# A change to a kernel

A Trainium2 kernel in raw Bass. Each change is traced through the code before it is run; then its result is given, and at the end why.

## The inputs

From the reference program:

~~~python
kernel_name = 'mk_gnn_resnorm_d4_gnn_r16_3f6014'
~~~

The reference program's inputs, by name, type and shape:

~~~text
x: float32 [1875, 256]
src: int32 [60000]
dst: int32 [60000]
edge_type_2: int32 [60000]
edge_type_8: int32 [60000]
L0_gnn_conv_weights: float32 [8, 4, 256, 64]
L0_gnn_attn_l: float32 [8, 4, 64]
L0_gnn_attn_r: float32 [8, 4, 64]
L0_gnn_h_bias: float32 [256]
L1_gnn_W_rel: float32 [2, 256, 256]
L1_gnn_b_rel: float32 [2, 256]
L1_gnn_W_ih: float32 [1024, 256]
L1_gnn_b_ih: float32 [1024]
L1_gnn_b_hh: float32 [1024]
L1_gnn_W1: float32 [128, 256]
L1_gnn_b1: float32 [128]
L1_gnn_W2: float32 [128, 128]
L1_gnn_b2: float32 [128]
L1_gnn_W3: float32 [256, 128]
L1_gnn_b3: float32 [256]
L2_gnn_W_proj1: float32 [256, 256]
L2_gnn_b_proj1: float32 [256]
L2_gnn_W_l1: float32 [256, 256]
L2_gnn_b_l1: float32 [256]
L2_gnn_W_r1: float32 [256, 256]
L2_gnn_W_proj2: float32 [256, 256]
L2_gnn_b_proj2: float32 [256]
L2_gnn_W_l2: float32 [256, 256]
L2_gnn_b_l2: float32 [256]
L2_gnn_W_r2: float32 [256, 256]
L3_gnn_weight: float32 [256, 256]
L3_gnn_attn_l: float32 [4, 64]
L3_gnn_attn_r: float32 [4, 64]
~~~

## The kernel

This version passes the check below. Parts that the changes do not touch are left out, as marked.

~~~python
import concourse.bass as bass
from concourse import mybir
from contextlib import ExitStack
F32 = mybir.dt.float32
F16 = mybir.dt.float16
BF16 = mybir.dt.bfloat16
I32 = mybir.dt.int32
SP, DVE, PE = mybir.EngineType.SP, mybir.EngineType.DVE, mybir.EngineType.PE
U16 = mybir.dt.uint16
ALU = mybir.AluOpType
ACT = mybir.ActivationFunctionType
AX = mybir.AxisListType
N = 1875
E = 60000
D = 256
P = 128
NT = -(-N // P)
NP = NT * P
NLAST = N - (NT - 1) * P
H = 4
HD = D // H
R8 = 8
R2 = 2
GR = 4
EP = GR * P * P
TILES = -(-E // P)
WIN = 16
WINS = -(-N // WIN)
NW = WINS * WIN
STEPS = E // P + WINS
SH = NT
KW = WIN * SH
PAD_DST = 2047
BIG = 1e30
EPS = 1e-5
Q = 4 * P
FW = D + H
PG = 4
NG = P // PG
AU = 32
AS = 8
A_N = (STEPS - AS) // AU
TABS_AT = 14
SC = -(-STEPS // P)
SFULL = SC - 1
GTAIL = -(-(STEPS - SFULL * P) // PG)
KOW = PG * SC * P
assert SFULL * P <= 512 and PG * P <= 512 and PG * SC * 3 * H <= 512
GB = 7
NGB = TILES // GB
assert NGB * GB == TILES and NGB % 2 == 1
BATCH = 16 * GB
N_IT = (NGB - 3) // 2
LINKS = 5 + 4 * N_IT + 4
LINE = 4
RSTEPS = E // P + NT
RB = 4
RBLK = -(-TILES // RB)
RRING = 32
NRB = RRING // RB
RG = 8
RGRP = -(-RSTEPS // RG)
ORING = 3
RSTRIDE = -(-RSTEPS // (2 * LINE)) * 2 * LINE
assert NT <= RRING - RB and RRING % RB == 0 and RG == 2 * RB
GROUPS = [(t, min(t + 4, NT)) for t in range(0, NT, 4)]
CW = NW // 4
CN = 3 * P
NC = NP // CN
CQ = -(-NW // NC)
STRIDE = -(-STEPS // LINE) * LINE
A_SLO, A_KEY, A_DJ, A_IDX, A_WS, A_WI, A_IOT = (STRIDE * i for i in range(7))
A_SEL = 7 * STRIDE
A_F = A_SEL + GR * STEPS
A_SUM = A_F + 4 * Q
A_DG = A_SUM + H * STEPS
A_BIG = A_DG + Q
A_W0 = A_BIG
A_XT0 = A_W0 + 2 * R8 * D
A_FS = A_XT0 + 2 * NP
A_IE = A_DG
A_RING = A_BIG
A_KO = A_RING + 2 * GB * FW
A_OHT = A_KO + 2048
A_ERW = A_OHT + 2048
A_ERS = A_ERW + WINS * 3 * H // 2
A_OH = A_OHT
A_SK = A_OH + AS * (P // 2 + KW)
A_EV = A_ERS
A_ET = A_KO
A_SELT = A_ET + 2 * 4 * P
A_S = A_BIG
A_FA = A_S + H * Q
A_BA = A_FA + H * Q
A_FL = A_BA + H * Q
A_ROW = A_FL + 4 * Q
A_OR = 2 * NP
A_TB = A_F + Q
A_DJR = A_F + 3 * Q
A_AL = A_SUM
A_HB = A_AL + H * Q
assert A_SK + 2 * AU <= A_ERS
assert A_TB % LINE == 0 and A_OR + ORING * RG * P <= A_TB and RSTRIDE <= Q
A_X = 0
A_XT = A_X + 2 * NP
A_B1 = A_XT + 2 * NP
A_B2 = A_B1 + NT * (D + 2 * H)
A_CH = A_B2 + 2 * NP
A_WT = A_CH + 2 * NW
A_REM = A_WT + 12 * D
A_BI = A_REM + D
A_END = A_BI + 4 * D
MW = 3 * D // 2
A_CNT = A_B1 + NT * MW
A_FB = A_WT - RRING * FW
assert A_FB >= A_HB + D and A_OR >= A_X + NT * D
assert A_CNT + NW <= A_CH and A_B1 + R2 * NT * MW <= A_WT and A_B1 + 12 * CN <= A_CNT
SPAN = (2048 + 1 - (P - 1)) // P - 1
assert A_ROW + 5 * Q <= A_END and A_ERS + P * SC * H <= A_END and A_KO + 3 * KOW // 2 <= A_ERW
def build(nc, rec, x, xT, edge0, w0, a0l, a0r, cols, hrow, wrel, brow, wih, w1, w2, w3, b3, wp1, bp1, wl1, bl1, wr1, wp2, bp2, wl2, bl2, wr2,
          wt3, a3l, a3r, out):
    ctx = ExitStack()
    with ctx:
        sb = lambda n, s, d: ctx.enter_context(nc.sbuf_tensor(n, s, d))
        sem = lambda n: ctx.enter_context(nc.semaphore(n))
        feat_t = nc.dram_tensor("feat_table", (NP * R8, FW), F32).ap()
        rows_t = nc.dram_tensor("edge_rows", (P, TILES * FW), F32).ap()
        er_t = nc.dram_tensor("er_table", (NP * R8, H), F32).ap()
        xt_t = nc.dram_tensor("xt_table", (NP, D + 2 * H), F32).ap()
        sorted_t = nc.dram_tensor("sorted_records", (EP, 4), I32).ap()
        al_t = nc.dram_tensor("al_table", (NP, H), F32).ap()
        AR = sb("arena", [P, A_END], F32)
        ADJ = sb("adjacency", [P, R2, NW * SH], U16)
# ... lines 134 to 143 left out
        GI = sb("gather_idx", [P, 2, GB], I32)
        TCOL = sb("step_tile", [P, SC], F32)
        BC = sb("bias_cols", [P, 32], F32)
        ST = sb("ln_stats", [P, NT, 6], F32)
        MV = sb("ln_mean_var", [P, NT, 2], F32)
        RS = sb("ln_rstd", [P, NT], F32)
        RC = sb("recip_count", [P, NT], F32)
        E3 = sb("edge_ends", [P, 2, NT], I32)
        S3 = sb("scores3", [P, 3, NT * H], F32)
        SC16 = sb("edge_cols", [P, 2, H * GR], F32)
        SCOL = sb("step_times_128", [P, SC], F32)
        NXT = sb("next_tile", [P, GR, 4], I32)
        FLG = sb("unsorted_flag", [P, 1], I32)
        FLF = sb("unsorted_count", [P, 3], F32)
        RD = sb("lane_ends", [P, 2, GR * H], F32)
        BANKS = ctx.enter_context(nc.psum_tensor("bank", [P, 8 * 512], F32))
        PS = [BANKS[:, 512 * i:512 * (i + 1)] for i in range(8)]
        def ar(off, *dims, dt=None):
            n = 1
            for d in dims:
                n *= d
            v = AR[:, off:off + n]
            if len(dims) == 2:
                v = v.rearrange("p (a b) -> p a b", b=dims[1])
            elif len(dims) == 3:
                v = v.rearrange("p (a b c) -> p a b c", b=dims[1], c=dims[2])
            return v
        EARLY = ADJ[:, :, :].rearrange("p r k -> p (r k)").bitcast(F32)
        RL = EARLY[:, 0:4 * Q].bitcast(I32)
        RLv = RL.rearrange("p (n f) -> p n f", f=4)
        LI = EARLY[:, 4 * Q:5 * Q].bitcast(I32)
        LJ = EARLY[:, 5 * Q:6 * Q].bitcast(I32)
        IDm = EARLY[:, 7 * Q:8 * Q]
        AT = EARLY[:, 8 * Q:8 * Q + 4 * Q * 2].rearrange("p (a n) -> p a n", a=2)
        TMP = EARLY[:, 16 * Q:20 * Q]
        VL = EARLY[:, 20 * Q:20 * Q + 128].rearrange("p (k n) -> p k n", k=2)
        ELS = EARLY[:, 21 * Q:21 * Q + NT * 64].rearrange("p (t n) -> p t n", n=64)
        SB0 = 24 * Q
        DT = EARLY[:, SB0:SB0 + Q]
        DLO, DHI = EARLY[:, SB0 + Q:SB0 + 2 * Q], EARLY[:, SB0 + 2 * Q:SB0 + 3 * Q]
        RT = EARLY[:, SB0 + 3 * Q:SB0 + 7 * Q].bitcast(I32)
        LD = EARLY[:, SB0 + 7 * Q:SB0 + 8 * Q]
# ... lines 186 to 188 left out
        CUR = EARLY[:, SB0 + 10 * Q + 16:SB0 + 10 * Q + 32]
        TOT = EARLY[:, SB0 + 10 * Q + 32:SB0 + 10 * Q + 48]
        RNK = EARLY[:, SB0 + 10 * Q + 48:SB0 + 10 * Q + 52]
        POS = EARLY[:, SB0 + 10 * Q + 52:SB0 + 10 * Q + 53].bitcast(I32)
        RS4 = EARLY[:, SB0 + 10 * Q + 56:SB0 + 10 * Q + 60].bitcast(I32)
        NTL = GR * P
        CMR = EARLY[:, SB0:SB0 + Q].bitcast(F16)[:, 0:RSTEPS]
        WSR = EARLY[:, SB0 + Q:SB0 + Q + RSTEPS]
        IDR = EARLY[:, SB0 + 2 * Q:SB0 + 2 * Q + RSTEPS]
        IDI = EARLY[:, SB0 + 3 * Q:SB0 + 3 * Q + RSTEPS].bitcast(I32)
        SELR = EARLY[:, SB0 + 4 * Q:SB0 + 4 * Q + GR * RSTEPS].rearrange("p (g s) -> p g s", g=GR)
        SLO, KEY, DJ, IDX, WS, IOT = (ar(o, STEPS) for o in (A_SLO, A_KEY, A_DJ, A_IDX, A_WS, A_IOT))
        OFF = ar(A_WI, STEPS).bitcast(I32)
        SEL = ar(A_SEL, GR, STEPS)
        Fl = ar(A_F, 4, Q)
        DST = Fl[:, 2, :].rearrange("p (g e) -> p g e", g=GR)
        SUM = ar(A_SUM, Q, H)
        AL = ar(A_AL, Q, H)
        DJR = ar(A_DJR, RSTEPS)
        RTAB = AR[:, A_TB:A_TB + RSTRIDE].bitcast(U16).rearrange('p (two s) -> p two s', two=2)
        HB = ar(A_HB, D)
        OHR = ar(A_OR, ORING, RG * P)
        DG = EARLY[:, 43 * Q:44 * Q]
        LKEY = EARLY[:, 44 * Q:44 * Q + GR * (P + 1)].rearrange("p (g e) -> p g e", g=GR)
        KEY16 = EARLY[:, 47 * Q:47 * Q + SC * P // 2].bitcast(F16).rearrange("p (c e) -> p c e", e=P)
        OFFP = EARLY[:, 45 * Q + 8:45 * Q + 8 + P * SC].bitcast(I32)
        ERF = EARLY[:, 48 * Q:48 * Q + WINS * H].rearrange("p (w h) -> p w h", h=H)
        ERG = EARLY[:, 49 * Q:49 * Q + WINS * H].rearrange("p (w h) -> p w h", h=H)
        OHS = [AR[:, A_OH + k * (P // 2 + KW):A_OH + k * (P // 2 + KW) + P // 2].bitcast(F16) for k in range(AS)]
        OHK = [AR[:, A_OH + k * (P // 2 + KW) + P // 2:A_OH + (k + 1) * (P // 2 + KW)].bitcast(F16) for k in range(AS)]
        EV = [AR[:, A_EV + k * KW:A_EV + (k + 1) * KW].bitcast(U16).rearrange("p (r k) -> p r k", r=R2) for k in range(AS)]
        W0 = ar(A_W0, 2, R8 * D)
        XT0 = ar(A_XT0, 2, NP)
        FS = ar(A_FS, 4, 512)
        IE = ar(A_IE, Q)
        RING = ar(A_RING, 2 * GB, FW)
        KO = [AR[:, A_KO + k * KOW // 2:A_KO + (k + 1) * KOW // 2].bitcast(F16) for k in range(3)]
        ERW = AR[:, A_ERW:A_ERS].bitcast(BF16)
        ERWv = ERW.rearrange("p (w q h) -> p w q h", q=3, h=H)
        ERS, ERSf = AR[:, A_ERS:A_ERS + P * SC * H].rearrange("p (a c h) -> p a c h", c=SC, h=H), ar(A_ERS, P * SC * H)
        ET, SELT = ar(A_ET, 2, 4 * P), ar(A_SELT, 2, 4 * P)
        S, FA, BA = ar(A_S, H, Q), ar(A_FA, H, Q), ar(A_BA, H, Q)
        FL = ar(A_FL, 4, Q)
        ROW = ar(A_ROW, 5, Q)
        FB, FBf = ar(A_FB, RRING, FW), ar(A_FB, RRING * FW)
        SK = ar(A_SK, 2, AU)
        SLO_KEY = ar(A_SLO, 2, STRIDE)
        X, XT = ar(A_X, NT, D), ar(A_XT, 2, NP)
        B1, B2 = ar(A_B1, NT, D), ar(A_B2, NT, D)
        MT = [AR[:, A_B1 + MW * i:A_B1 + MW * (i + 1)] for i in range(R2 * NT)]
        CNTS = ar(A_CNT, NW)
        def parts(i):
            return [MT[i].bitcast(BF16)[:, D * q:D * (q + 1)] for q in range(3)]
        def chunk(at, k, wide):
            if wide:
                return AR[:, at + k * NW:at + (k + 1) * NW]
            return AR[:, at + k * NW // 2:at + (k + 1) * NW // 2].bitcast(F16)
        REM = ar(A_REM, D)
        CH1, CH2 = A_XT, A_CH
        XT3 = ar(A_B1, NT, D + 2 * H)
        G3 = ar(A_B2, NT, D + 2 * H)
        AG3 = ar(A_B2 + NT * (D + 2 * H), NT, H)
        T64 = ar(A_XT, NT, HD)
        B2T = ar(A_B2, 2, NP)
        CH = ar(A_CH, 2, NW)
        HC = [ar(A_WT + 1024 + k * 2 * CN, 2, CN) for k in range(2)]
        WREL = ar(A_WT, 2 * R2, D).rearrange("p (k r) n -> p k r n", k=2)
        WIH = ar(A_WT + 1024, 2, 3 * D)
# ... lines 257 to 261 left out
        BROW = ar(A_BI, 4 * D)
        BPF = AR[:, A_BI:A_BI + 2 * D].bitcast(BF16)
        BP = BPF.rearrange("p (b n) -> p b n", n=D)
        BHI, BMID, BLO = (AR[:, A_CH + 2 * D * j:A_CH + 2 * D * (j + 1)].bitcast(BF16) for j in range(3))
        BREM = ar(A_CH + 6 * D, 4 * D)
        GT = ar(A_B1, 6, CN)
        CC, HN, X1, X2 = ar(A_B1 + 6 * CN, 2, CN), ar(A_B1 + 8 * CN, 2, CN), ar(A_B1 + 10 * CN, CN), ar(A_B1 + 11 * CN, CN)
        names = """bias_ready turn_cols kb_mm ld_rec ld_w0 ld_xt ld_at ld_e3 consts fields idx_mm idx_ev vl_done tab_mm tab_ev tab_st feat_mm
            feat_ev diag_done bc_mm cmp_done ws_mm selr_ready djr_mm sel_ready fld_mm fld_ev steps_done a_oh a_mm a_ev a_add
            pool_link lane_mm lane_ev flags_in flags_mm tail_ready tail_mm cin_ready cin_mm exp_ready exp_done
            alpha_ready als_mm als_ev r_all r_oh r_wgt r_mm ld_hb ld_x ld_bc ld_wt1 ht_ready ht_add
            var_ready std_ready ln_done xt_mm xt_eva xt_evd h_mm h_ev m_mm m_ev chunk_ready chunk_used agg_eva
            agg_evd gate_mm gate_ev c_ready tc_ready hn_ready x1_mm x1_ev x2_mm x2_ev x3_mm x3_add ld_wt2 ld_wt3
            p_mm p_ev hi_ready cnt_red cnt_mm big_mm o_mm o_ready nrm_done h_ready pool_gate vl3_done t_mm t_ev t_st key_mm
            key_ev er_st er_ld erw_ready kc_ev oht er_mm er_red et_mm et_ev selt sc_mm flag_cmp flag_mm
            flag_ready srt_oh srt_hist srt_add srt_pre srt_a srt_b srt_c srt_d srt_e srt_put srt_link
            srt_in srt_t srt_tv ld_sorted g3 s3_ready s3_exp out_st dve_link""".split()
        s = {n: sem(n) for n in names}
        fs_st = [sem(f"feat_stored{i}") for i in range(4)]
        g_done = [sem(f"scores_gathered{i}") for i in range(2)]
        f_done = [sem(f"rows_loaded{i}") for i in range(NRB)]
        r_st = [sem(f"rows_stored{i}") for i in range(2)]
        def offsets(engine, step, n, most, table=OFF):
            return nc.values_load_multi_w_load_instructions(
                table[0:1, bass.ds(step, n)],
                engines=[engine], min_val=0, max_val=most,
                skip_runtime_bounds_check_because="window and tile numbers of the walk stay in range for any sorted edges")[1]
        def kc_total(n):
            return PG * n + min(n, GTAIL)
        block = ctx.enter_context(nc.Block())
        @block.sync
        def _(sp):
# ... lines 294 to 300 left out
            sp.dma_start(XT0, xT.rearrange("(k p) n -> p k n", k=2)).then_inc(s["ld_xt"], 16)
            sp.dma_start(E3[:, :, :], edge0).then_inc(s["ld_e3"], 16)
            sp.dma_start(BC[:, 0:20], cols).then_inc(s["ld_bc"], 16)
            sp.wait_ge(s["flag_ready"], 1)
            unsorted = sp.value_load(FLG[0:1, 0:1], min_val=0, max_val=EP)
            with sp.If(unsorted >= 1):
                sp.dma_start(RT.rearrange("p (t f) -> p t f", f=4),
                             rec[0:EP, :].rearrange("(t e) f -> e t f", e=P)).then_inc(s["srt_in"], 16)
            ftr = feat_t.rearrange("(t p r) d -> t p r d", p=P, r=R8)
            def store_scores():
                sp.wait_ge(s["tab_ev"], 2)
                sp.dma_start(er_t.rearrange("(t p r) h -> p t (r h)", p=P, r=R8), ELS[:, :, 32:64]).then_inc(s["er_st"], 16)
                for t in range(NT):
                    sp.dma_start(ftr[t, :, :, D:FW], ELS[:, t, 0:32].rearrange("p (r h) -> p r h", h=H)).then_inc(s["tab_st"], 16)
# ... lines 315 to 322 left out
            def store(k, tiles):
                sp.dma_start(rows_b[:, tiles, :], RING[:, GB * k:GB * (k + 1), :]).then_inc(r_st[k], 16)
# ... lines 325 to 338 left out
            def first_weights():
                for r in range(R2):
                    sp.dma_start(WREL[:, :, r, :], wrel[r, :, :].rearrange("(k p) n -> p k n", k=2)).then_inc(s["ld_wt1"], 16)
                for i, b in enumerate((brow[0:1, :], brow[1:2, :], b3)):
                    sp.dma_start(BROW[0:3, D * i:D * (i + 1)], b.broadcast_to([3, D])).then_inc(s["ld_wt1"], 16)
            for b in range(RBLK):
                t0, t1 = RB * b, min(RB * (b + 1), TILES)
                if b >= NRB:
                    sp.wait_ge(s["r_mm"], min(RSTEPS, t0 - RRING + RB + NT - 1))
                q = RB * (b % NRB)
                sp.dma_start(FB[:, q:q + t1 - t0, :], rows_b[:, t0:t1, :]).then_inc(f_done[b % NRB], 16)
                if b == NRB - 1:
                    first_weights()
            sp.wait_ge(s["m_ev"], 3 * R2 * NC)
            sp.wait_ge(s["ld_wt1"], 16 * 5)
            sp.dma_start(WIH, wih.rearrange("(k p) n -> p k n", k=2)).then_inc(s["ld_wt1"], 16)
            sp.dma_start(W1s, w1.rearrange("(k p) n -> p k n", k=2)).then_inc(s["ld_wt1"], 16)
            sp.dma_start(W2s, w2).then_inc(s["ld_wt1"], 16)
            sp.dma_start(W3s, w3).then_inc(s["ld_wt1"], 16)
            sp.wait_ge(s["x3_mm"], NC)
            for i, w in enumerate((wp1, wl1, wr1, wp2, wl2, wr2)):
                sp.dma_start(W2L[i], w.rearrange("(k p) n -> p k n", k=2)).then_inc(s["ld_wt2"], 16)
# ... lines 361 to 378 left out
        def _(pool):
# ... lines 380 to 399 left out
            with pool.If(unsorted >= 1):
                g.memset(TRI, 1.0).then_inc(s["srt_t"], 1)
                g.memset(TRIT, 1.0).then_inc(s["srt_t"], 1)
                pool.wait_ge(s["srt_t"], 2)
                g.affine_select(out=TRI, in_=TRI, compare_op=ALU.is_gt, fill=0.0, base=0,
                                pattern=[[-1, P]], channel_multiplier=1)
                g.affine_select(out=TRIT, in_=TRIT, compare_op=ALU.is_gt, fill=0.0, base=0,
                                pattern=[[1, P]], channel_multiplier=-1).then_inc(s["srt_tv"], 1)
                with pool.Fori(0, NTL) as i:
                    pool.wait_ge(s["srt_e"], i + 1)
                    pool.sem_inc(s["pool_gate"], 1)
                    g.indirect_dma_start(out=sorted_t, out_offset=bass.IndirectOffsetOnAxis(ap=POS, axis=0),
                                         in_=RS4, in_offset=None).then_inc(s["srt_put"], 16)
                pool.wait_ge(s["srt_put"], 16 * NTL)
                pool.dma_start(RL.rearrange("p (g n) -> p g n", g=GR),
                               sorted_t.rearrange("(g t e) f -> t g (e f)", g=GR, t=P)).then_inc(s["ld_sorted"], 16)
            pool.wait_ge(s["er_st"], 16)
            pool.dma_start(ERF, er_t[0:NW * R8, :].rearrange("(w c) h -> c w h", c=P)).then_inc(s["er_ld"], 16)
            def issue(k, cols):
                g.tensor_copy(GI[:, k, :], IE[:, cols]).then_inc(s["pool_link"], 1)
            def gathers(k):
                for j in range(GB):
                    g.indirect_dma_start(out=RING[:, GB * k + j, :], out_offset=None, in_=feat_t,
                                         in_offset=bass.IndirectOffsetOnAxis(ap=GI[:, k, j:j + 1], axis=0))\
                     .then_inc(g_done[k], 16)
            def collect(k, cols):
                g.tensor_copy(SUM[:, cols, :], RING[:, GB * k:GB * (k + 1), D:FW]).then_inc(s["pool_link"], 1)
# ... lines 427 to 455 left out
            pool.wait_ge(g_done[0], (N_IT + 2) * BATCH)
            collect(0, slice(GB * last, GB * NGB))
            pool.wait_ge(s["ld_e3"], 16)
            pool.wait_ge(s["t_st"], 32 * len(GROUPS))
            for t in range(NT):
                g.indirect_dma_start(out=AG3[:, t, :], out_offset=None, in_=al_t,
                                     in_offset=bass.IndirectOffsetOnAxis(ap=E3[:, 0, t:t + 1], axis=0)).then_inc(s["g3"], 16)
                g.indirect_dma_start(out=G3[:, t, :], out_offset=None, in_=xt_t,
                                     in_offset=bass.IndirectOffsetOnAxis(ap=E3[:, 1, t:t + 1], axis=0)).then_inc(s["g3"], 16)
        @block.scalar
        def _(act):
            a = nc.scalar
            for i in range(NT * 4):
                act.wait_ge(s["feat_mm"], i + 1)
                if i >= 4:
# ... lines 471 to 478 left out
            ZN = NW * SH * R2 // 2
            Z0 = 44 * Q
            ZW = Z0 // NG
            def zero(lo, hi):
                return a.activation(EARLY[:, lo:hi], ones[:, 0:1].to_broadcast([P, hi - lo]), ACT.Copy, scale=0.0)
# ... lines 484 to 501 left out
            def a_evac(i, st):
                act.wait_ge(s["a_mm"], i * AU + (st + 1))
                a.activation(EV[st % AS].rearrange("p r k -> p (r k)"), PS[4 + st % 4][:, 0:R2 * KW], ACT.Copy)\
                 .then_inc(s["a_ev"], 1)
# ... lines 506 to 517 left out
            act.wait_ge(s["exp_ready"], 1)
            a.activation(S.rearrange("p h n -> p (h n)"), S.rearrange("p h n -> p (h n)"), ACT.Exp).then_inc(s["exp_done"], 1)
            for h in range(H):
                act.wait_ge(s["als_mm"], h + 1)
                a.activation(AL[:, :, h], PS[h][:, :], ACT.Copy).then_inc(s["als_ev"], 1)
            def ln_sqrt(n):
                act.wait_ge(s["var_ready"], n)
                a.activation(RS[:, :], MV[:, :, 1], ACT.Sqrt).then_inc(s["std_ready"], 1)
            def xt_evac(n):
                for q in range(4):
                    act.wait_ge(s["xt_mm"], 8 * n + 2 * q + 1)
                    w = min(512, NP - 512 * q)
                    a.activation(XT[:, 0, 512 * q:512 * q + w], PS[2 * q][:, 0:w], ACT.Copy).then_inc(s["xt_eva"], 1)
            ln_sqrt(1)
            xt_evac(0)
            act.wait_ge(s["ld_bc"], 16)
            def message(n, bank, wide):
                dst = MT[n % (R2 * NT)][:, 0:D] if wide else parts(n % (R2 * NT))[0]
                a.activation(dst, PS[bank][:, 0:D], ACT.Relu).then_inc(s["hi_ready"], 1)
            def messages1(wide):
                for i in range(R2 * NC + 1):
                    if i < R2 * NC:
# ... lines 540 to 546 left out
                    if i:
                        for j in range(3):
                            act.wait_ge(s["m_mm"], 3 * (i - 1) + j + 1)
                            message(3 * (i - 1) + j, 4 + j, wide)
                act.wait_ge(s["m_mm"], 3 * R2 * NC)
                for c in range(R2 * SH):
                    r, sh = c // SH, c % SH
# ... lines 554 to 563 left out
            def agg_evac(dst, total):
                act.wait_ge(s["chunk_used"], total)
                for j in range(4):
                    a.activation(dst[:, 1, CW * j:CW * (j + 1)], PS[4 + j][:, 0:CW], ACT.Copy).then_inc(s["agg_eva"], 1)
            agg_evac(XT, R2 * SH)
            funcs = (ACT.Sigmoid, ACT.Sigmoid, ACT.Tanh, ACT.Tanh, ACT.Sigmoid, ACT.Sigmoid)
            for c in range(NC):
                for j in range(6):
                    act.wait_ge(s["gate_mm"], 6 * c + j + 1)
                    if j == 0 and c:
                        act.wait_ge(s["hn_ready"], c)
                    a.activation(GT[:, j, :], PS[j][:, 0:CN], funcs[j], bias=BC[:, 20 + j:21 + j]).then_inc(s["gate_ev"], 1)
                act.wait_ge(s["c_ready"], c + 1)
                a.activation(CC, CC, ACT.Tanh).then_inc(s["tc_ready"], 1)
                act.wait_ge(s["x1_mm"], c + 1)
                a.activation(X1, PS[6][:, 0:CN], ACT.Relu, bias=BC[:, 18:19]).then_inc(s["x1_ev"], 1)
                act.wait_ge(s["x2_mm"], c + 1)
                a.activation(X2, PS[7][:, 0:CN], ACT.Relu, bias=BC[:, 19:20]).then_inc(s["x2_ev"], 1)
            ln_sqrt(2)
            xt_evac(1)
            for v in range(2):
                def messages2(wide):
                    for t in range(NT):
                        act.wait_ge(s["p_mm"], NT * v + t + 1)
                        message(t, t % 4, wide)
# ... lines 589 to 593 left out
                act.wait_ge(s["o_ready"], NT * (v + 1))
                a.activation(RS[:, :], RS[:, :], ACT.Sqrt).then_inc(s["nrm_done"], 1)
                if v == 0:
                    xt_evac(2)
            ln_sqrt(3)
            xt_evac(3)
            for t in range(NT):
                act.wait_ge(s["t_mm"], t + 1)
                a.activation(XT3[:, t, :], PS[t % 4][:, 0:D + 2 * H], ACT.Copy).then_inc(s["t_ev"], 1)
            act.wait_ge(s["s3_ready"], 1)
            a.activation(S3[:, 0, :], S3[:, 0, :], ACT.Exp).then_inc(s["s3_exp"], 1)
            ln_sqrt(4)
        @block.vector
        def _(dve):
            v = nc.vector
            chain = [0]
            def link(ins):
                chain[0] += 1
                ins.then_inc(s["dve_link"], 1)
                dve.wait_ge(s["dve_link"], chain[0])
            LDv = LD.rearrange("p (g e) -> p g e", g=GR)
            LIf = EARLY[:, 7 * Q:8 * Q].rearrange("p (g e) -> p g e", g=GR)
            def sort_records():
                n = [0]
                def slink(ins):
                    n[0] += 1
                    ins.then_inc(s["srt_link"], 1)
                    dve.wait_ge(s["srt_link"], n[0])
# ... lines 622 to 632 left out
                with dve.Fori(0, NTL) as i:
                    v.tensor_scalar(OL, iota128[:, :], DLO[:, bass.ds(i, 1)], None, ALU.is_equal)
                    v.tensor_scalar(HI16, iota16[:, :], DHI[:, bass.ds(i, 1)], None, ALU.is_equal).then_inc(s["srt_oh"], 1)
                    dve.wait_ge(s["srt_hist"], i + 1)
                    v.tensor_tensor(CUR, CUR, PS[3][:, 0:16], ALU.add).then_inc(s["srt_add"], 1)
# ... lines 638 to 644 left out
                slink(v.tensor_tensor(CUR, JNK[:, 16:32], PS[2][:, 0:16], ALU.add))
                dve.wait_ge(s["srt_in"], 16)
                dve.wait_ge(s["srt_tv"], 1)
                K = 3
                base = n[0]
                with dve.Fori(0, NTL) as i:
# ... lines 651 to 663 left out
                    dve.wait_ge(s["srt_link"], i * K + (base + 3))
                    v.tensor_reduce(RNK[:, 1:2], JNK4[:, 0:16], AX.X, ALU.add).then_inc(s["srt_add"], 1)
                    dve.wait_ge(s["srt_add"], i * 2 + (NTL + 1))
                    v.tensor_copy(RS4, RT[:, bass.ds(i * 4, 4)])
# ... lines 668 to 670 left out
                    dve.wait_ge(s["srt_put"], i * 16 + 16)
                dve.wait_ge(s["ld_sorted"], 16)
            dve.wait_ge(s["ld_rec"], 32)
            dst_i = RLv[:, :, 1].rearrange("p (g e) -> p g e", g=GR)
            v.tensor_copy(LDv, dst_i)
            link(v.tensor_tensor(LIf[:, :, 0:P - 1], dst_i[:, :, 0:P - 1], dst_i[:, :, 1:P], ALU.is_gt))
            link(v.tensor_tensor(LIf[:, :, P - 1], dst_i[:, :, P - 1], NXT[:, :, 1], ALU.is_gt))
            v.tensor_reduce(FLF[:, 0:1], LIf.rearrange("p g e -> p (g e)"), AX.X, ALU.add).then_inc(s["flag_cmp"], 1)
            dve.wait_ge(s["flag_mm"], 1)
            v.tensor_copy(FLG[:, 0:1], PS[0][:, 0:1]).then_inc(s["flag_ready"], 1)
# ... lines 681 to 723 left out
            CMP = TMP[:, 0:STEPS // 2 + 1].bitcast(F16)[:, 0:STEPS]
# ... lines 725 to 783 left out
            def compare(g):
                dve.wait_ge(s["kc_ev"], kc_total(g + 1))
                w = KOW if g < GTAIL else PG * SFULL * P
                v.tensor_scalar(KO[g % 3][:, 0:w], KO[g % 3][:, 0:w], pcol[:, 0:1], None, ALU.is_equal).then_inc(s["oht"], 1)
            def sum_parts(g):
                dve.wait_ge(s["er_mm"], g + 1)
                n = PG * SC
                v.tensor_reduce(ERSf[:, n * H * g:n * H * (g + 1)],
                                PS[4 + g % 2][:, 0:n * 3 * H].rearrange("p (s q h) -> p s h q", q=3, h=H), AX.X, ALU.add)\
                 .then_inc(s["er_red"], 1)
# ... lines 794 to 804 left out
            def onehots(st, lo, key):
                v.tensor_scalar(OHS[st % AS], iota128[:, :], lo, None, ALU.is_equal)
                v.tensor_scalar(OHK[st % AS], iota480[:, :], key, None, ALU.is_equal).then_inc(s["a_oh"], 1)
            def add_step(i, st, off):
                dve.wait_ge(s["a_ev"], i * AU + (st + 1))
                dve.wait_ge(s["a_add"], i * AU + (st + 1))
                dst = ADJ[:, :, bass.ds(off, KW)]
                v.tensor_tensor(dst, dst, EV[st % AS], ALU.add).then_inc(s["a_add"], 1)
            dve.wait_ge(s["a_add"], 1)
            def step_cols(st):
                return SLO[:, st:st + 1], KEY[:, st:st + 1]
# ... lines 816 to 864 left out
                def scans():
                    for h in range(H):
                        ins = v.tensor_tensor_scan(rev(dst[:, h, :]), rev(flags), rev(S[:, h, :]), ident_, op0, op)
                    return ins
# ... lines 869 to 911 left out
            def weigh(b):
                t0, t1 = RB * b, min(RB * (b + 1), TILES)
                dve.wait_ge(f_done[b % NRB], 16 * (b // NRB + 1))
                q = RB * (b % NRB)
                rows = FB[:, q:q + t1 - t0, 0:D].rearrange("p t (h d) -> p t h d", h=H)
                al = AL[:, t0:t1, :].rearrange("p t (h a) -> p t h a", a=1).to_broadcast([P, t1 - t0, H, HD])
                v.tensor_tensor(rows, rows, al, ALU.mult).then_inc(s["r_wgt"], 1)
            def places(i):
                n = min(RG, RSTEPS - RG * i)
                if i >= ORING:
                    dve.wait_ge(s["r_mm"], RG * (i - ORING + 1))
                v.tensor_tensor(OHR[:, i % ORING, 0:n * P].rearrange("p (s j) -> p s j", j=P),
                                iota128[:, :].rearrange("p (a j) -> p a j", a=1).to_broadcast([P, n, P]),
                                DJR[:, RG * i:RG * i + n].rearrange("p (s a) -> p s a", a=1).to_broadcast([P, n, P]),
                                ALU.is_equal).then_inc(s["r_oh"], 1)
# ... lines 927 to 950 left out
            def layer_norm(first=0):
                lns[0] += 1
                if first < NT:
                    for t in range(first, NT):
                        ins = v.bn_stats(ST[:, t, :], X[:, t, :])
                    link(ins)
                for t in range(NT):
                    ins = v.bn_aggr(MV[:, t, :], ST[:, t, :])
                link(ins)
                v.tensor_scalar(MV[:, :, 1], MV[:, :, 1], EPS, None, ALU.add).then_inc(s["var_ready"], 1)
                dve.wait_ge(s["std_ready"], lns[0])
                link(v.reciprocal(RS[:, :], RS[:, :]))
                for t in range(NT):
                    ins = v.tensor_scalar(X[:, t, :], X[:, t, :], MV[:, t, 0:1], RS[:, t:t + 1], ALU.subtract, ALU.mult)
                    if t % 4 == 3 or t == NT - 1:
                        ins.then_inc(s["ln_done"], 1)
            def xt_evac(n):
                for q in range(4):
                    dve.wait_ge(s["xt_mm"], 8 * n + 2 * q + 2)
                    w = min(512, NP - 512 * q)
                    v.tensor_copy(XT[:, 1, 512 * q:512 * q + w], PS[2 * q + 1][:, 0:w]).then_inc(s["xt_evd"], 1)
            def bias_parts(n):
                row = lambda ap: ap[0:3, 0:n * D]
                part = lambda q: ident[0:3, q:q + 1]
                link(v.tensor_copy(row(BHI), row(BROW)))
                link(v.tensor_tensor(row(BREM), row(BROW), row(BHI), ALU.subtract))
                link(v.tensor_copy(row(BMID), row(BREM)))
                link(v.tensor_tensor(row(BLO), row(BREM), row(BMID), ALU.subtract))
                link(v.tensor_scalar(row(BPF), row(BHI), part(0), None, ALU.mult))
                link(v.scalar_tensor_tensor(row(BPF), row(BMID), part(1), row(BPF), ALU.mult, ALU.add))
                v.scalar_tensor_tensor(row(BPF), row(BLO), part(2), row(BPF), ALU.mult, ALU.add).then_inc(s["bias_ready"], 1)
                dve.wait_ge(s["bias_ready"], n - 2)
# ... lines 983 to 986 left out
            def rest(n, slot, bank, done, before):
                hi, mid, lo = parts(slot)
                dve.wait_ge(s["hi_ready"], n + 1)
                if before:
                    dve.wait_ge(done, before)
                link(v.scalar_tensor_tensor(REM, PS[bank][:, 0:D], 0.0, hi, ALU.max, ALU.subtract))
                link(v.tensor_copy(mid, REM))
                v.tensor_tensor(lo, REM, mid, ALU.subtract).then_inc(done, 1)
            def no_rest(n, done):
                dve.wait_ge(s["hi_ready"], n + 1)
                dve.sem_inc(s["dve_link"], 2)
                dve.sem_inc(done, 1)
# ... lines 999 to 1006 left out
            def agg_evac(dst, total):
                dve.wait_ge(s["chunk_used"], total)
                for j in range(4):
                    v.tensor_copy(dst[:, 0, CW * j:CW * (j + 1)], PS[j][:, 0:CW])
                v.memset(dst[:, :, NW:NP], 0.0).then_inc(s["agg_evd"], 1)
            agg_evac(XT, R2 * SH)
            for c in range(NC):
# ... lines 1014 to 1029 left out
                v.tensor_reduce(CNTS[:, n0:n1], ADJ[:, :, SH * n0:SH * n1].rearrange("p r (n s) -> p n r s", s=SH), AX.XY, ALU.add)\
                 .then_inc(s["cnt_red"], 1)
            dve.wait_ge(s["x3_add"], NC)
            layer_norm(NT - 3)
            xt_evac(1)
# ... lines 1035 to 1042 left out
            base = R2 * SH
            def both(u, c, wide):
                if c >= 2:
                    dve.wait_ge(s["chunk_used"], base + u * SH + c - 1)
                a0, a1 = (ADJ[:, r, :].rearrange("p (n s) -> p n s", s=SH)[:, :, c] for r in range(R2))
                v.tensor_tensor(chunk(CH2, c % 2, wide), a0, a1, ALU.add).then_inc(s["chunk_ready"], 1)
            for u in range(2):
                with dve.If(large < 1):
# ... lines 1051 to 1066 left out
                for t in range(NT):
# ... lines 1068 to 1071 left out
                    v.tensor_tensor_reduce(out=CH[:, 0, 0:D], in0=B1[:, t, :], in1=B1[:, t, :], scale=1.0, scalar=0.0,
                                           op0=ALU.mult, op1=ALU.add, accum_out=RS[:, t:t + 1]).then_inc(s["o_ready"], 1)
                dve.wait_ge(s["nrm_done"], u + 1)
                link(v.tensor_scalar(RS[:, :], RS[:, :], 1e-12, None, ALU.max))
# ... lines 1076 to 1092 left out
                                          AX.X, ALU.add)
                    if (lr, k) == (1, 1):
                        ins.then_inc(s["vl3_done"], 1)
                    else:
                        link(ins)
            xt_evac(3)
            dve.wait_ge(s["g3"], 16 * 2 * NT)
            a3 = lambda j: S3[:, j, :].rearrange("p (t h) -> p t h", h=H)
            link(v.tensor_tensor(a3(0), AG3, G3[:, :, D + H:D + 2 * H], ALU.add))
            link(v.scalar_tensor_tensor(S3[:, 0, :], S3[:, 0, :], 0.01, S3[:, 0, :], ALU.mult, ALU.max))
            m3 = S3[:, 1, 0:NT]
            link(v.tensor_reduce(m3, a3(0), AX.X, ALU.max))
            v.tensor_tensor(a3(0), a3(0), m3.rearrange("p (t a) -> p t a", a=1).to_broadcast([P, NT, H]),
                            ALU.subtract).then_inc(s["s3_ready"], 1)
            dve.wait_ge(s["s3_exp"], 1)
            link(v.tensor_reduce(m3, a3(0), AX.X, ALU.add))
            link(v.reciprocal(m3, m3))
            link(v.tensor_tensor(a3(0), a3(0), m3.rearrange("p (t a) -> p t a", a=1).to_broadcast([P, NT, H]), ALU.mult))
            for t in range(NT):
                gv = G3[:, t, 0:D].rearrange("p (h d) -> p h d", h=H)
                ins = v.tensor_tensor(gv, gv, S3[:, 0, H * t:H * t + H].rearrange("p (h a) -> p h a", a=1).to_broadcast([P, H, HD]), ALU.mult)
            link(ins)
            for t in range(NT):
                ins = v.tensor_reduce(T64[:, t, :], G3[:, t, 0:D].rearrange("p (h d) -> p d h", h=H), AX.X, ALU.add)
            link(ins)
            for t in range(NT):
                xv = X[:, t, :].rearrange("p (h d) -> p h d", h=H)
                ins = v.tensor_tensor(xv, xv, T64[:, t, :].rearrange("p (a d) -> p a d", a=1).to_broadcast([P, H, HD]), ALU.add)
            link(ins)
            layer_norm()
        @block.tensor
        def _(pe):
            mm = nc.tensor.matmul
            tr = nc.tensor.transpose
            pe.wait_ge(s["consts"], 1)
            pe.wait_ge(s["flag_cmp"], 1)
# ... lines 1129 to 1131 left out
            with pe.If(unsorted >= 1):
# ... lines 1133 to 1139 left out
                pe.wait_ge(s["srt_a"], 2)
                pe.wait_ge(s["srt_tv"], 1)
                mm(PS[1][:, 0:16], ones[:, :], CUR, start=True, stop=True)
                mm(PS[2][:, 0:16], TRIT, CUR, start=True, stop=True).then_inc(s["srt_pre"], 1)
# ... lines 1144 to 1154 left out
            def score_tables():
                pe.wait_ge(s["vl_done"], 4)
                for t in range(NT):
                    for k in range(2):
                        ins = mm(PS[6 + t // 8][:, 64 * (t % 8):64 * (t % 8 + 1)], XT0[:, k, P * t:P * (t + 1)],
                                 VL[:, k, :], start=(k == 0), stop=(k == 1))
                ins.then_inc(s["tab_mm"], 1)
            def last_destinations():
                pe.wait_ge(s["diag_done"], 1)
                pe.wait_ge(s["idx_ev"], 1)
                mm(PS[4][:, :], ones[:, :], DG, start=True, stop=True).then_inc(s["bc_mm"], 1)
            def windows_begun():
                pe.wait_ge(s["tab_ev"], 2)
                pe.wait_ge(s["cmp_done"], 1)
                CMP = TMP[:, 0:STEPS // 2 + 1].bitcast(F16)[:, 0:STEPS]
                mm(PS[5][:, :], ones16[:, :], CMP[:, 0:512], start=True, stop=True)
                mm(PS[6][:, 0:STEPS - 512], ones16[:, :], CMP[:, 512:STEPS], start=True, stop=True)
                mm(PS[7][:, 0:RSTEPS], ones16[:, :], CMR, start=True, stop=True).then_inc(s["ws_mm"], 1)
            def select(lhs, b0):
                for (bank, lo, hi) in ((b0, 0, 512), (b0 + 1, 512, STEPS)):
                    for g in range(GR):
                        ins = mm(PS[bank][:, 0:hi - lo], lhs(g), SEL[:, g, lo:hi], start=(g == 0), stop=(g == GR - 1))
                return ins
            def step_field(n, f):
                if n == 0:
                    pe.wait_ge(s["sel_ready"], 1)
                if n >= 2:
                    pe.wait_ge(s["fld_ev"], n - 1)
                select(lambda g: Fl[:, f, P * g:P * (g + 1)], 4 + 2 * (n % 2)).then_inc(s["fld_mm"], 1)
            def step_keys(c):
                pe.wait_ge(s["fld_ev"], 2)
                if c >= 2:
                    pe.wait_ge(s["key_ev"], c - 1)
                n = min(P, STEPS - P * c)
                for g in range(GR):
                    ins = mm(PS[6 + c % 2][0:n, 0:P + 1], SEL[:, g, P * c:P * c + n], LKEY[:, g, :],
                             start=(g == 0), stop=(g == GR - 1))
                ins.then_inc(s["key_mm"], 1)
            def row_places():
                pe.wait_ge(s["selr_ready"], 1)
                pe.wait_ge(s["steps_done"], 1)
                for g in range(GR):
                    ins = mm(PS[4][:, 0:RSTEPS], Fl[:, 2, P * g:P * (g + 1)], SELR[:, g, :], start=(g == 0), stop=(g == GR - 1))
                ins.then_inc(s["djr_mm"], 1)
# ... lines 1199 to 1218 left out
            def broadcast_keys(g):
                for j in range(PG):
                    if g:
                        pe.wait_ge(s["kc_ev"], kc_total(g - 1) + j + 1)
                    if j == 0 and g >= 2:
                        pe.wait_ge(s["kc_ev"], kc_total(g - 1))
                    p = PG * g + j
                    row = ident16[:, p:p + 1].to_broadcast([P, P])
                    ins = mm(PS[j][:, 0:SFULL * P], row, KEY16[:, 0:SFULL, :].rearrange("p c e -> p (c e)"), start=True, stop=True)
                    if g < GTAIL:
                        ins = mm(PS[6 + g % 2][:, P * j:P * (j + 1)], row, KEY16[:, SFULL, :], start=True, stop=True)
                    ins.then_inc(s["kb_mm"], 1)
            def er_group(g):
                offs = offsets(PE, PG * SC * g, PG * SC, 3 * H * (WINS - 1), OFFP)
                pe.wait_ge(s["oht"], g + 1)
                if g >= 2:
                    pe.wait_ge(s["er_red"], g - 1)
                for j in range(PG):
                    for c in range(SC if g < GTAIL else SFULL):
                        k = SC * j + c
                        lo = 512 * j + P * c if c < SFULL else 512 * PG + P * j
                        ins = mm(PS[4 + g % 2][:, 3 * H * k:3 * H * (k + 1)], KO[g % 3][:, lo:lo + P],
                                 ERW[:, bass.ds(offs[k], 3 * H)], start=True, stop=True)
                ins.then_inc(s["er_mm"], 1)
# ... lines 1243 to 1248 left out
            def step_transposes(c):
                n = min(P, STEPS - P * c)
                if c >= 2:
                    pe.wait_ge(s["et_ev"], c - 1)
                for h in range(H):
                    ins = tr(PS[4 + c % 2][0:n, P * h:P * (h + 1)], ERS[:, 0:n, c, h], ident[:, :])
                ins.then_inc(s["et_mm"], 1)
# ... lines 1256 to 1266 left out
            def count(i, st):
                pe.wait_ge(s["a_oh"], i * AU + (st + 1))
                if st >= 4:
                    pe.wait_ge(s["a_ev"], i * AU + (st - 3))
                mm(PS[4 + st % 4][:, 0:R2 * KW], OHS[st % AS], OHK[st % AS], start=True, stop=True).then_inc(s["a_mm"], 1)
# ... lines 1272 to 1310 left out
            for st in range(RSTEPS):
# ... lines 1312 to 1318 left out
                mm(BANKS[:, bass.ds(outs[st % RG], D)], OHR[:, (st // RG) % ORING, P * (st % RG):P * (st % RG + 1)],
                   FBf[:, bass.ds(rows[st % RG], D)], start=False, stop=False, skip_group_check=True).then_inc(s["r_mm"], 1)
            pe.wait_ge(s["ht_add"], 8)
            pe.wait_ge(s["flag_cmp"], 2)
            mm(PS[4][:, 0:1], ones[:, :], FLF[:, 2:3], start=True, stop=True).then_inc(s["big_mm"], 1)
            def transpose_x(n, src, ready, before):
                for q in range(4):
                    pe.wait_ge(ready, before + q + 1)
                    for k in range(2):
                        for j in range(min(4, NT - 4 * q)):
                            ins = tr(PS[2 * q + k][:, P * j:P * (j + 1)], src[:, 4 * q + j, P * k:P * (k + 1)], ident[:, :])
                        ins.then_inc(s["xt_mm"], 1)
                pe.wait_ge(s["xt_eva"], 4 * (n + 1))
                pe.wait_ge(s["xt_evd"], 4 * (n + 1))
# ... lines 1333 to 1336 left out
            def hidden(i):
                r, c = i // NC, i % NC
                if i >= 2:
                    pe.wait_ge(s["h_ev"], 2 * (i - 1))
                for fo in range(2):
                    for k in range(2):
                        ins = mm(PS[2 * (i % 2) + fo][:, 0:CN], WREL[:, k, r, P * fo:P * (fo + 1)],
                                 XT[:, k, CN * c:CN * (c + 1)], start=(k == 0), stop=(k == 1))
                    ins.then_inc(s["h_mm"], 1)
            hidden(0)
            pe.wait_ge(s["bias_ready"], 1)
            for i in range(R2 * NC):
# ... lines 1349 to 1354 left out
                for j in range(3):
# ... lines 1356 to 1359 left out
                    ins.then_inc(s["m_mm"], 1)
            pe.wait_ge(s["m_ev"], 3 * R2 * NC)
            def aggregate(at, n, first):
                def products(wide):
                    for c in range(n):
                        pe.wait_ge(s["chunk_ready"], first + c + 1)
                        ch = chunk(at, c % 2, wide)
                        ms = [MT[c][:, 0:D]] if wide else parts(c)
                        for q, m in enumerate(ms):
                            for fo in range(2):
                                for j in range(4):
                                    ins = mm(PS[4 * fo + j][:, 0:CW], m[:, P * fo:P * (fo + 1)], ch[:, CW * j:CW * (j + 1)],
                                             start=(c == 0 and q == 0), stop=(c == n - 1 and q == len(ms) - 1))
                        ins.then_inc(s["chunk_used"], 1)
                with pe.If(large < 1):
                    products(False)
                with pe.If(large >= 1):
                    products(True)
            aggregate(CH1, R2 * SH, 0)
            pe.wait_ge(s["ld_wt1"], 16 * 9)
            pe.wait_ge(s["agg_evd"], 1)
            pe.wait_ge(s["agg_eva"], 4)
            for c in range(NC):
                cs = slice(CN * c, CN * (c + 1))
                if c:
                    pe.wait_ge(s["gate_ev"], 6 * c)
                for j in range(6):
                    for k in range(2):
                        ins = mm(PS[j][:, 0:CN], WIH[:, k, P * j:P * (j + 1)], XT[:, k, cs], start=(k == 0), stop=(k == 1))
                    ins.then_inc(s["gate_mm"], 1)
                pe.wait_ge(s["hn_ready"], c + 1)
                if c:
                    pe.wait_ge(s["x3_add"], c)
                for k in range(2):
                    ins = mm(PS[6][:, 0:CN], W1s[:, k, :], HN[:, k, :], start=(k == 0), stop=(k == 1))
                ins.then_inc(s["x1_mm"], 1)
                pe.wait_ge(s["x1_ev"], c + 1)
                mm(PS[7][:, 0:CN], W2s, X1, start=True, stop=True).then_inc(s["x2_mm"], 1)
                pe.wait_ge(s["x2_ev"], c + 1)
                for j in range(3):
# ... lines 1400 to 1403 left out
            transpose_x(1, X, s["ln_done"], 4)
            pe.wait_ge(s["cnt_red"], NC)
            for t in range(NT):
                w = min(P, NW - P * t)
# ... lines 1408 to 1476 left out
def kernel(**inputs):
    import concourse.bacc as bacc
    from concourse.bass_utils import run_bass_kernel_spmd as run
    nc = bacc.Bacc("TRN2", target_bir_lowering=False, num_devices=1)
    arrays, args = {}, []
    for name, a in layout(inputs):
        arrays["in_" + name] = a
        args.append(nc.dram_tensor("in_" + name, a.shape, mybir.dt.from_np(a.dtype), kind="ExternalInput").ap())
    args.append(nc.dram_tensor("out_0", (N, D), F32, kind="ExternalOutput").ap())
    build(nc, *args)
    r = run(nc, [arrays], core_ids=[0])
    return r.results[0]["out_0"]
~~~

## The check

Each version is built for the chip and then run in the instruction-level simulator with its race detector on. The run must end, and the outputs must be finite and agree with the reference within bounds. A version can fail by a data race, a semaphore race, a deadlock, NaN or inf, wrong values, a read of memory that it has not written, or a refusal by the build. The simulator fills memory that was never written with NaN and refuses most reads of bytes that still belong to an earlier tile.

## Change 1, to the kernel above

~~~diff
--- before.py
+++ after.py
@@ -600,9 +600,11 @@
             for t in range(NT):
                 act.wait_ge(s["t_mm"], t + 1)
                 a.activation(XT3[:, t, :], PS[t % 4][:, 0:D + 2 * H], ACT.Copy).then_inc(s["t_ev"], 1)
-            act.wait_ge(s["s3_ready"], 1)
-            a.activation(S3[:, 0, :], S3[:, 0, :], ACT.Exp).then_inc(s["s3_exp"], 1)
-            ln_sqrt(4)
+            for q, (t0, t1) in enumerate(GROUPS):
+                act.wait_ge(s["s3_ready"], q + 1)
+                a.activation(S3[:, 0, H * t0:H * t1], S3[:, 0, H * t0:H * t1], ACT.Exp).then_inc(s["s3_exp"], 1)
+                act.wait_ge(s["var_ready"], 3 + q + 1)
+                a.activation(RS[:, t0:t1], MV[:, t0:t1, 1], ACT.Sqrt).then_inc(s["std_ready"], 1)
         @block.vector
         def _(dve):
             v = nc.vector
@@ -1096,30 +1098,44 @@
                     else:
                         link(ins)
             xt_evac(3)
-            dve.wait_ge(s["g3"], 16 * 2 * NT)
-            a3 = lambda j: S3[:, j, :].rearrange("p (t h) -> p t h", h=H)
-            link(v.tensor_tensor(a3(0), AG3, G3[:, :, D + H:D + 2 * H], ALU.add))
-            link(v.scalar_tensor_tensor(S3[:, 0, :], S3[:, 0, :], 0.01, S3[:, 0, :], ALU.mult, ALU.max))
-            m3 = S3[:, 1, 0:NT]
-            link(v.tensor_reduce(m3, a3(0), AX.X, ALU.max))
-            v.tensor_tensor(a3(0), a3(0), m3.rearrange("p (t a) -> p t a", a=1).to_broadcast([P, NT, H]),
-                            ALU.subtract).then_inc(s["s3_ready"], 1)
-            dve.wait_ge(s["s3_exp"], 1)
-            link(v.tensor_reduce(m3, a3(0), AX.X, ALU.add))
-            link(v.reciprocal(m3, m3))
-            link(v.tensor_tensor(a3(0), a3(0), m3.rearrange("p (t a) -> p t a", a=1).to_broadcast([P, NT, H]), ALU.mult))
-            for t in range(NT):
-                gv = G3[:, t, 0:D].rearrange("p (h d) -> p h d", h=H)
-                ins = v.tensor_tensor(gv, gv, S3[:, 0, H * t:H * t + H].rearrange("p (h a) -> p h a", a=1).to_broadcast([P, H, HD]), ALU.mult)
-            link(ins)
-            for t in range(NT):
-                ins = v.tensor_reduce(T64[:, t, :], G3[:, t, 0:D].rearrange("p (h d) -> p d h", h=H), AX.X, ALU.add)
-            link(ins)
-            for t in range(NT):
-                xv = X[:, t, :].rearrange("p (h d) -> p h d", h=H)
-                ins = v.tensor_tensor(xv, xv, T64[:, t, :].rearrange("p (a d) -> p a d", a=1).to_broadcast([P, H, HD]), ALU.add)
-            link(ins)
-            layer_norm()
+            a3 = lambda j, t0, t1: S3[:, j, H * t0:H * t1].rearrange("p (t h) -> p t h", h=H)
+            wide = lambda ap, n: ap.rearrange("p (t a) -> p t a", a=1).to_broadcast([P, n, H])
+            for q, (t0, t1) in enumerate(GROUPS):
+                n = t1 - t0
+                dve.wait_ge(s["g3"], 16 * 2 * t1)
+                sc, m3 = a3(0, t0, t1), S3[:, 1, t0:t1]
+                flat = S3[:, 0, H * t0:H * t1]
+                link(v.tensor_tensor(sc, AG3[:, t0:t1, :], G3[:, t0:t1, D + H:D + 2 * H], ALU.add))
+                link(v.scalar_tensor_tensor(flat, flat, 0.01, flat, ALU.mult, ALU.max))
+                link(v.tensor_reduce(m3, sc, AX.X, ALU.max))
+                v.tensor_tensor(sc, sc, wide(m3, n), ALU.subtract).then_inc(s["s3_ready"], 1)
+                dve.wait_ge(s["s3_exp"], q + 1)
+                link(v.tensor_reduce(m3, sc, AX.X, ALU.add))
+                link(v.reciprocal(m3, m3))
+                link(v.tensor_tensor(sc, sc, wide(m3, n), ALU.mult))
+                for t in range(t0, t1):
+                    gv = G3[:, t, 0:D].rearrange("p (h d) -> p h d", h=H)
+                    ins = v.tensor_tensor(gv, gv, S3[:, 0, H * t:H * t + H].rearrange("p (h a) -> p h a", a=1).to_broadcast([P, H, HD]), ALU.mult)
+                link(ins)
+                for t in range(t0, t1):
+                    ins = v.tensor_reduce(T64[:, t, :], G3[:, t, 0:D].rearrange("p (h d) -> p d h", h=H), AX.X, ALU.add)
+                link(ins)
+                for t in range(t0, t1):
+                    xv = X[:, t, :].rearrange("p (h d) -> p h d", h=H)
+                    ins = v.tensor_tensor(xv, xv, T64[:, t, :].rearrange("p (a d) -> p a d", a=1).to_broadcast([P, H, HD]), ALU.add)
+                link(ins)
+                for t in range(t0, t1):
+                    ins = v.bn_stats(ST[:, t, :], X[:, t, :])
+                link(ins)
+                for t in range(t0, t1):
+                    ins = v.bn_aggr(MV[:, t, :], ST[:, t, :])
+                link(ins)
+                v.tensor_scalar(MV[:, t0:t1, 1], MV[:, t0:t1, 1], EPS, None, ALU.add).then_inc(s["var_ready"], 1)
+                dve.wait_ge(s["std_ready"], 3 + q + 1)
+                link(v.reciprocal(RS[:, t0:t1], RS[:, t0:t1]))
+                for t in range(t0, t1):
+                    ins = v.tensor_scalar(X[:, t, :], X[:, t, :], MV[:, t, 0:1], RS[:, t:t + 1], ALU.subtract, ALU.mult)
+                ins.then_inc(s["ln_done"], 1)
         @block.tensor
         def _(pe):
             mm = nc.tensor.matmul
@@ -1379,14 +1395,18 @@
             pe.wait_ge(s["ld_wt1"], 16 * 9)
             pe.wait_ge(s["agg_evd"], 1)
             pe.wait_ge(s["agg_eva"], 4)
+            def gates(c):
+                for j in range(6):
+                    if c:
+                        pe.wait_ge(s["gate_ev"], 6 * c - 5 + j)
+                    for k in range(2):
+                        ins = mm(PS[j][:, 0:CN], WIH[:, k, P * j:P * (j + 1)], XT[:, k, CN * c:CN * (c + 1)],
+                                 start=(k == 0), stop=(k == 1))
+                    ins.then_inc(s["gate_mm"], 1)
+            gates(0)
             for c in range(NC):
-                cs = slice(CN * c, CN * (c + 1))
-                if c:
-                    pe.wait_ge(s["gate_ev"], 6 * c)
-                for j in range(6):
-                    for k in range(2):
-                        ins = mm(PS[j][:, 0:CN], WIH[:, k, P * j:P * (j + 1)], XT[:, k, cs], start=(k == 0), stop=(k == 1))
-                    ins.then_inc(s["gate_mm"], 1)
+                if c + 1 < NC:
+                    gates(c + 1)
                 pe.wait_ge(s["hn_ready"], c + 1)
                 if c:
                     pe.wait_ge(s["x3_add"], c)
~~~

### Trace

1. The diff by hunk.
   - ACT tail: one Exp over `S3[:, 0, :]` and `ln_sqrt(4)` become four group passes over `GROUPS` = (0,4), (4,8), (8,12), (12,15). It touches `s3_ready`, `s3_exp`, `var_ready`, `std_ready`, S3, RS and MV.
   - DVE tail: the one wait on `g3` and the whole-width work become four groups. It touches `g3`, AG3, G3, S3, T64, X, ST, MV, RS and `ln_done`.
   - PE gates: `gates(c + 1)` is issued before the wait on `hn_ready` of chunk c. It touches PS[0..5], WIH, XT, `gate_ev` and `gate_mm`.

2. ACT/DVE handshake counts. Three `layer_norm` uses precede, matching `ln_sqrt(1)` to `ln_sqrt(3)`, so `var_ready` and `std_ready` stand at 3. For q=0 the DVE raises `s3_ready` to 1, ACT runs Exp and raises `s3_exp` to 1, and the DVE waits for 1. Then `var_ready` goes to 4, ACT waits for `3 + q + 1` = 4, `std_ready` goes to 4, and the DVE waits for 4. At q=1 the values are 2, 2, 5, 5; at q=3 they are 4, 4, 7, 7. Each is a strict alternation between two engines, so no cycle forms and no increment comes early.

3. Slices and same-engine order in the DVE tail. For q=3, n=3, `flat` is S3 columns 48 to 60, `m3` is `S3[:, 1, 12:15]`, and the broadcast is [P,3,4]. All fit S3 [P,3,60]. Is each dependent read behind a wait? The score add, leaky max, max reduce, sum reduce, reciprocal and multiply are each inside `link`. The subtract is followed by the `s3_exp` wait, which follows ACT's wait on that subtract. The loops over t put `link(ins)` on the last instruction; the next loop reads only after it. `bn_stats`, `bn_aggr` and the EPS add are ordered the same way, and the reciprocal of RS waits for `std_ready`. The final subtract/multiply reads MV column 0 and RS after `link`. Successive groups use disjoint slices.

4. `ln_done` and the store. The old final `layer_norm` incremented at t = 3, 7, 11 and 14, four times. The new one increments after each group's last tile, the same four points and tiles. The consumer is in left-out lines, but it sees the same counts standing for the same tiles. Later groups write other X tiles than those already announced.

5. Gate banks. Could `gates(c + 1)` overwrite a bank before ACT has read it? For c=1, j=0 the wait is `gate_ev` >= 6*1-5+0 = 1, ACT's read of PS[0] for chunk 0. For j=5 it is 6, the read of PS[5]. For c=4 (NC = 1920/384 = 5), j=0 needs 19 = 18+1, the first read of chunk 3, and j=5 needs 24. Each wait names exactly the reader of that bank; the ACT reads of later j are in other banks.

6. Could the gate order hang? `gates(1)` needs ACT's six evacuations of chunk 0, which need `gate_mm` 1 to 6 from `gates(0)`, already issued. Next PE waits `hn_ready` >= 1, which DVE makes from chunk 0's GT and CC; ACT's Tanh needs only `c_ready`. ACT reaches chunk 1 after X1 and X2, which PE issues after `hn_ready` 1. It then waits `hn_ready` >= 1 at j=0 before rewriting GT. For c=4 there is no `gates(5)`. The order advances. XT and WIH: the waits on `agg_evd`, `agg_eva` and `ld_wt1` precede `gates(0)`, and SP replaces weights only after `x3_mm` reaches NC, later in the PE stream than every gate product.

7. Do the third-layer products share banks 0 to 5? Their lines are left out. In the old order chunk c+1's gate products followed those of chunk c with no `x3_add` wait among the printed gate lines, and the `x3_add` wait stands just before the write to PS[6]. The printed lines give no clash, so this place is not the basis for a verdict.

8. The `g3` waits. The producer on the Pool queue is, for t in 0..14, two `indirect_dma_start` calls, AG3 then G3, each `.then_inc(s["g3"], 16)`, with no wait in between. So up to 30 DMAs are in flight on one semaphore, with a total of 480. The old consumer waited for `16 * 2 * NT` = 480, which only full completion of all of them reaches. The new waits are `16 * 2 * t1`: 128, 256, 384 and 480.

9. Does 128 mean that the first eight gathers landed? The Trainium skill's page on DMA states that a DMA's 16 engines finish independently and post +1 each, and that with two DMAs in flight on one semaphore a wait for an earlier multiple can pass on the later DMA's early completions. A concrete case: gathers 1 to 7 give 112, gather 8 (G3, t=3) gives 10 from ten engines, and gather 9 (AG3, t=4) gives 6 from engines that ran ahead. The sum is 128, and part of `G3[:, 3, :]` is still unwritten. The same can happen at 256 and 384; only 480 is unambiguous.

10. Does anything else order these reads? Is there a Pool wait between gathers, or a second semaphore? The printed loop has neither, and the DVE's next instruction after the wait is the add that reads `AG3[:, t0:t1, :]` and `G3[:, t0:t1, D + H:D + 2 * H]`. Common queue does not help: the same page says that DMAs sharing an engine or a queue are not ordered in their writes. Elsewhere the printed kernel gives slots their own semaphores (`g_done`, `f_done`, `r_st`, `fs_st`) or waits for the sum of everything issued, as with `t_st` at `32 * len(GROUPS)`.

11. Weighing. The gate reordering and the group handshakes close by counts. The partial waits on `g3` do not close: the value 128 can be met by increments of different DMAs. This is a property of the program on every schedule, independent of the data. The first expression of it is the wait itself, so a semaphore race is expected before the stale read of G3 or AG3 that would follow from it. A data race report on those buffers is the next most likely form.

Verdict before the run: it fails with a semaphore race (chance of passing: 8 in 100).

### Result

The version failed with a semaphore race.

~~~text
SemaphoreRace: DVE (I-5087) waits for semaphore $229 g3 >= 128, which can be met by Pool (I-780) (incremented it to 16), Pool (I-783) (incremented it to 32), Pool (I-786) (incremented it to 48), Pool (I-789) (incremented it to 64), Pool (I-792) (incremented it to 80), Pool (I-795) (incremented it to 96), Pool (I-798) (incremented it to 112), Pool (I-801) (incremented it to 128) and also by Pool (I-822) (incremented it to 240), Pool (I-825) (incremented it to 256), Pool (I-828) (incremented it to 272), Pool (I-831) (incremented it to 288), Pool (I-834) (incremented it to 304), Pool (I-837) (incremented it to 320), Pool (I-840) (incremented it to 336), Pool (I-843) (incremented it to 352): on hardware the wait may pass after either.
~~~

## Trying a fix

Steps 8 to 10 found it. Pool (I-780) to (I-801) are the eight `g3` increments meant by >= 128; Pool (I-822) to (I-843), gathers 15 to 22, are others that can meet it. A repair must order later groups' increments after those counted; a Pool wait does so without new semaphores.

~~~diff
--- before.py
+++ after.py
@@ -459,4 +459,6 @@
             pool.wait_ge(s["t_st"], 32 * len(GROUPS))
             for t in range(NT):
+                if t and t % 4 == 0:
+                    pool.wait_ge(s["g3"], 16 * 2 * t)
                 g.indirect_dma_start(out=AG3[:, t, :], out_offset=None, in_=al_t,
                                      in_offset=bass.IndirectOffsetOnAxis(ap=E3[:, 0, t:t + 1], axis=0)).then_inc(s["g3"], 16)
~~~

Pool waits for `g3` at 128, 256 and 384, each the sum of all gathers issued so far, so every later increment follows the counted ones and the DVE waits name whole groups. Pool waits on nothing from the DVE there, so no cycle forms. The main risk is a second fault behind this one: the left-out `ln_done` consumer or the left-out third-layer products beside the earlier gates. The printed counts for both close, so a pass is likely. Chance of passing: 87 in 100.

The patched version passed the check.

The run confirms that the three Pool waits remove the race; the patched version was not run on a chip. It cures the fault but adds more order than needed: Pool drains each group of gathers before issuing the next, so the overlap between groups of gathers is given up. The grouped tail and early gates stay. The forecast's "A repair must order later groups' increments after those counted" is too strict: one semaphore for each group, or later increments ordered after the DVE's wait, would also repair it. The forecast's "The printed counts for both close" is too wide: the third-layer products' lines and banks are left out.

## Why change 1 failed

The rule comes from the Trainium skill's DMA page: engines finish independently, and with two DMAs in flight on one semaphore an earlier multiple can be reached by a later DMA's early completions. The old wait, `16 * 2 * NT` = 480, was the sum of all increments and so was safe. A chip can be harmed too: the page reports stale reads, seen on trn2 in one test program, when DMAs in flight share one semaphore.

The trace in hindsight. The forecast before the first run was right. Step 8 and step 9 decided it, and both hold. The example in step 9 recounts correctly, 112 + 10 + 6 = 128; its particular schedule was not run. Step 4 and step 7 rested on left-out lines and said so. The patched version keeps the grouped tail and the early gates and passed, so in the simulator the doubts about `ln_done`, the bank order and the gate order led to no failure.

To carry over. When one wait for a semaphore's whole total is split into partial waits, check whether several DMAs can be in flight on it at once; if so, a partial count does not say which have landed, and give each awaited group its own semaphore, or order every increment that a wait does not count after that wait or after the increments it counts. Here the issuing engine does the latter by waiting for one group's full count before it issues the next.
